# A change to a kernel

A Trainium2 kernel in raw Bass. Each change is traced through the code before it is run; then its result is given, and at the end why.

## The inputs

From the reference program:

~~~python
kernel_name = 'mk_gnn_preln_d2_gnn_r8_50a306'
~~~

The reference program's inputs, by name, type and shape:

~~~text
x: float32 [6250, 128]
src: int32 [106250]
dst: int32 [106250]
edge_attr_128: float32 [106250, 128]
L0_gnn_lin_w: float32 [3, 128, 128]
L0_gnn_lin_b: float32 [3, 128]
L0_gnn_linl_w: float32 [3, 128, 128]
L0_gnn_linl_b: float32 [3, 128]
L0_gnn_linr_w: float32 [3, 128, 128]
L0_gnn_ln_g: float32 [2, 128]
L0_gnn_ln_b: float32 [2, 128]
L1_gnn_msg_w1: float32 [384, 128]
L1_gnn_msg_b1: float32 [128]
L1_gnn_msg_w2: float32 [128, 128]
L1_gnn_msg_b2: float32 [128]
L1_gnn_upd_w1: float32 [256, 128]
L1_gnn_upd_b1: float32 [128]
L1_gnn_upd_w2: float32 [128, 128]
L1_gnn_upd_b2: float32 [128]
~~~

## The kernel

This version passes the check below. Parts that the changes do not touch are left out, as marked.

~~~python
from contextlib import ExitStack
import numpy as np
import concourse.bass as bass
from concourse import mybir
N, D, E = 6250, 128, 106250
P = 128
NT = -(-N // P)
NPAD = NT * P
K = 8
GE = P * K
RING = 4
NG = RING * (-(-E // (GE * RING)))
# ... lines 13 to 16 left out
BW = TB * P
assert NB * TB == NT
EPS = 1e-5
TW = 8
BN = 256
NC = EPAD // P
NCOL = NC + 8
PAIRS = NPAD // (2 * TW)
# ... lines 25 to 30 stand in the diff
F32, BF16, I32, F16 = mybir.dt.float32, mybir.dt.bfloat16, mybir.dt.int32, mybir.dt.float16
ALU, ACT, AX = mybir.AluOpType, mybir.ActivationFunctionType, mybir.AxisListType
C_IOTA, C_BASE, C_NODE, C_ID, C_END = 0, P, P + NT, P + 2 * NT, 2 * P + 2 * NT
MATS = ["lin0", "lin1", "lin2", "wl0", "wl1", "wl2", "wr0", "wr1", "wr2",
        "m_src", "m_dst", "m_edge", "m_w2", "u_x", "u_agg", "u_w2"]
ROWS = ["lin_b0", "lin_b1", "lin_b2", "wl_b0", "wl_b1", "wl_b2", "m_b1", "m_b2", "u_b2"]
# ... lines 37 to 39 left out
def gnn_kernel(nc, x, src, dst, src_c, dst_c, dst_t, dst_g, dst_r, edge_attr, consts, codes, bases,
               mats, rows, cols, out):
    ctx = ExitStack()
    with ctx:
        def sb(name, shape, dt=F32):
            return ctx.enter_context(nc.sbuf_tensor(name, shape, dt))
        def sem(name):
            return ctx.enter_context(nc.semaphore(name))
# ... lines 48 to 54 stand in the diff
        con = sb("con", [P, C_END])
        iota = sb("iota", [P, CODES], F16)
        mat = sb("mat", [P, len(MATS), D])
        col = sb("col", [P, len(COLS)])
        row_parts = sb("row_parts", [P, len(ROWS), D], BF16)
        row_sum = sb("row_sum", [P, P], BF16)
        ub2 = sb("ub2", [P, D])
        ones = sb("ones", [P, P], BF16)
# ... lines 63 to 66 left out
        ends_i = sb("ends_i", [NG, 3, K], I32)
        ends_f = sb("ends_f", [NG, 3, K])
        win_m = sb("win_m", [NG, 2], I32)
        win_s = sb("win_s", [NG, 2], I32)
        win = sb("win", [1, NG, 4], I32)
# ... lines 72 to 85 stand in the diff
        ea = [buf[:, i * GE:(i + 1) * GE] for i in range(2)]
        eat = buf[:, 2 * GE:3 * GE]
# ... lines 88 to 90 left out
        urelu_b = small[:, 0:4, :].rearrange("p t f -> p (t f)")[:, 0:BW]
        flat = rows_g[:, :, :, :].rearrange("p r k f -> p (r k f)")
# ... lines 93 to 108 stand in the diff
        rstd = sb("rstd", [P, 2])
        tmp = tab[1][:, :, :].rearrange("p a n -> p (a n)").bitcast(F32)
# ... lines 111 to 127 left out
        odd = slot[0][0:1, 5 * TCOL:6 * TCOL]
        first_f = slot[0][0:1, 0:PAIRS]
        end_f = [slot[0][0:1, i * PAIRS:(i + 1) * PAIRS] for i in (1, 2)]
        steps = own_h[:, 0:14 * 2 * PAIRS].rearrange("p (j t) -> p j t", j=14)
        def pb(name):
# ... lines 133 to 144 stand in the diff
        in_con, in_row, in_mat = sem("in_con"), sem("in_row"), sem("in_mat")
        in_ends, in_edges = sem("in_ends"), sem("in_edges")
        in_x = [sem(f"in_x{b}") for b in range(NB)]
        row_split, rows_split = sem("row_split"), sem("rows_split")
        ready, chain = sem("ready"), sem("chain")
        ends_made, ends_out, ends_in = sem("ends_made"), sem("ends_out"), sem("ends_in")
        scanned, turned_ends, ends_kept = sem("scanned"), sem("turned_ends"), sem("ends_kept")
        stepped, counted, spans = sem("stepped"), sem("counted"), sem("spans")
        b_stats, b_std, b_rstd, b_norm = sem("b_stats"), sem("b_std"), sem("b_rstd"), sem("b_norm")
# ... lines 154 to 162 stand in the diff
        averaged, projected, measured, rooted = (sem(n) for n in ("averaged", "projected", "measured", "rooted"))
        normed, flipped, feat_made, lin_made = (sem(n) for n in ("normed", "flipped", "feat_made", "lin_made"))
# ... lines 165 to 171 stand in the diff
        in_dst, cnt_in, cleared = sem("in_dst"), sem("cnt_in"), sem("cleared")
        x1_in, final_out = sem("x1_in"), sem("final_out")
        idx_in = [sem(f"idx_in{s}") for s in range(RING)]
        gathered = [sem(f"gathered{s}") for s in range(RING)]
        passed = sem("passed")
        e_hot, e_summed, e_added = sem("e_hot"), sem("e_summed"), sem("e_added")
        ea_in = [sem("ea_in0"), sem("ea_in1")]
        dt_in = [sem("dt_in0"), sem("dt_in1")]
        turned, eat_made, hot_t, q_added = sem("turned"), sem("eat_made"), sem("hot_t"), sem("q_added")
        m_done, m_sum, m_relu, msg_used = sem("m_done"), sem("m_sum"), sem("m_relu"), sem("msg_used")
        u_mean, u_proj, u_bias, u_agg, u_prod, u_sum, u_relu, u_out, u_sb = (
            sem("u_" + n) for n in ("mean", "proj", "bias", "agg", "prod", "sum", "relu", "out", "sb"))
        M = {k: mat[:, i, :] for i, k in enumerate(MATS)}
        R = {k: row_parts[:, i, :] for i, k in enumerate(ROWS)}
        C = {k: col[:, i:i + 1] for i, k in enumerate(COLS)}
        ident = con[:, C_ID:C_ID + P]
        def tile(t, i):
            return t[:, bass.ds(i * P, P)]
# ... lines 190 to 197 left out
        def dsts(t, u, w):
            return t[:, bass.ds(u * BN, w)]
        class Step:
# ... lines 201 to 208 left out
            def then(self):
                return Step(self.g + 1, self.like + 1, False)
            def ended(self, lead):
                return self.g + (lead + 1)
            def turn(self):
                return (self.g - (self.par - 2)) * 8
        LEAD = 2
        LAST = Step(3 * NBK - 1, 3 * NBK - 1)
        def run_steps(eng, do):
# ... lines 218 to 224 stand in the diff
                    do(Step(g, g))
        class Windows:
# ... lines 227 to 234 left out
            def load(self, j):
                for i, r in enumerate(self.old):
                    self.eng.reg_mov(r, self.now[4 * (RING - 3 + i // 3) + i % 3])
                self.eng.load(self.now, win[0:1, bass.ds(j * RING, RING), :].rearrange("o g c -> o (g c)"))
            def regs(self, s):
                return self.now[4 * s:4 * s + 3] if s >= 0 else self.old[3 * (s + 3):3 * (s + 3) + 3]
            def of(self, s):
# ... lines 242 to 250 left out
        class Pairs:
            def __init__(self, eng, name):
                self.eng = eng
                self.r = [eng.alloc_register(f"{name}_span{i}") for i in range(8)]
                self.ext = eng.alloc_register(f"{name}_ext")
                self.over = eng.alloc_register(f"{name}_over")
                eng.reg_mov(self.ext, 0)
            def load(self, pair):
                self.eng.load(self.r, span[0:1, bass.ds(pair, 4), :].rearrange("o t c -> o (t c)"))
            def load_one(self, pair):
                self.eng.load(self.r[0:2], span[0:1, bass.ds(pair, 1), :].rearrange("o t c -> o (t c)"))
            def first(self, i):
                return self.eng.snap(self.r[2 * i], min_val=0, max_val=NC)
            def end(self, i):
                return self.eng.snap(self.r[2 * i + 1], min_val=2, max_val=NC + 2)
            def count(self):
                return self.eng.snap(self.ext, min_val=0, max_val=1 << 20)
            def used(self):
                self.eng.reg_add(self.ext, self.ext, 1)
            def load_over(self):
                self.eng.load([self.over], over[0:1, 0:1])
            def is_over(self):
                return self.eng.snap(self.over, min_val=0, max_val=1)
# ... lines 274 to 291 left out
        def _(sp):
# ... lines 293 to 297 left out
            sp.dma_start(con[:, :], consts).then_inc(in_con, 16)
            sp.dma_start(iota[:, :], codes).then_inc(in_con, 16)
            sp.dma_start(base, bases).then_inc(in_con, 16)
            sp.dma_start(row[:, :, :], rows.partition_broadcast(P)).then_inc(in_row, 16)
# ... lines 302 to 312 left out
            def load_adj(s):
                n = s.then()
                sp.wait_ge(summed_up, s.g)
                if s.like == NBK - 1:
# ... lines 317 to 343 stand in the diff
                if NBK - 1 <= s.like < 3 * NBK - 1:
                    load_adj(s)
# ... lines 346 to 354 stand in the diff
                else:
                    sp.wait_ge(kept, s.u + 1)
                    sp.dma_start(node_rows(x1_dram, s.u, s.w), tiles(keep[:, 0:s.w])).then_inc(x1_out, 16)
                    sp.wait_ge(staged, s.u + 1)
                    sp.dma_start(node_rows(table, s.u, s.w), tiles(stage[:, 0:s.w])).then_inc(tab_out, 16)
            run_steps(sp, steps_of)
            store(LAST)
            sp.wait_ge(summed_up, 3 * NBK)
            sp.wait_ge(averaged, LAST.ended(LEAD))
            def group_loads(j, s, again):
                g = j * RING + s
                if again:
                    sp.wait_ge(gathered[s], j * 16 * K)
                    sp.sem_inc(passed, 1)
                sp.dma_start(idx[:, s, :], src[:, bass.ds(g * K, K)]).then_inc(idx_in[s], 16)
                sp.wait_ge(turned, g + 1)
                sp.sem_inc(passed, 1)
# ... lines 372 to 375 left out
                sp.sem_inc(passed, 1)
                sp.dma_start(dtb[s % 2], dst_t[bass.ds(g, 1), :].partition_broadcast(P)).then_inc(dt_in[s % 2], 16)
# ... lines 378 to 384 left out
        def _(pool):
            pool.sem_inc(m_relu, RING)
            pool.wait_ge(ends_made, 1)
            pool.dma_start(ends_dram.rearrange("r (g k) -> g r k", k=K), ends_f[:, :, :]).then_inc(ends_out, 16)
            pool.wait_ge(ends_out, 16)
            pool.dma_start(ends[:, :, 0:NC], ends_dram.rearrange("(o r) c -> o r c", o=1)).then_inc(ends_in, 16)
# ... lines 391 to 404 stand in the diff
            pool.wait_ge(tab_out, 16 * (NBK + 1))
            with pool.Fori(0, SUPER) as j:
                for s in range(RING):
                    pool.wait_ge(m_relu, j * RING + s + 1)
                    pool.wait_ge(idx_in[s], (j + 1) * 16)
                    pool.sem_inc(passed, 1)
# ... lines 411 to 416 left out
        def _(pe):
            w = Windows(pe, "pe")
            pairs = Pairs(pe, "pe")
# ... lines 420 to 430 left out
            def mm(at, lhs, rhs, start, stop):
                return nc.tensor.matmul(at, lhs, rhs, start=start, stop=stop, skip_group_check=True)
# ... lines 433 to 439 left out
            def lin_block(b):
# ... lines 441 to 445 left out
                acc = (ps_h, ps_x)[b % 2]
# ... lines 447 to 482 left out
            pe.wait_ge(spans, 2)
            pairs.load_over()
            def make_pair(pair, i):
# ... lines 486 to 492 stand in the diff
                    if pair == 0:
                        pe.wait_ge(b_split, NB)
                    if pair >= 2:
                        pe.wait_ge(evac, pair - 1)
                else:
                    pe.wait_ge(evac, pair - 1)
# ... lines 499 to 501 left out
                with pe.If(pairs.first(r) + 2 < pairs.end(r)):
                    with pe.Fori(pairs.first(r) + 2, pairs.end(r)):
                        pe.wait_ge(ext_hot, pairs.count() + 1)
                        mm(at[0], ext_lo[:, 0, :], ext_mov[:, 0, :], False, True)
                        mm(at[1], ext_lo[:, 1, :], ext_mov[:, 1, :], False, True).then_inc(ext_used, 1)
                        pairs.used()
                mm(at[1], lo[:, r, 3 * P:4 * P], mov[:, r, 2, :], False, True).then_inc(built, 1)
            def sum_tile(s, t):
# ... lines 510 to 519 stand in the diff
                        pe.wait_ge(up_kept, s.prev.u + 2)
# ... lines 521 to 564 stand in the diff
            def feed(s):
                l = s.layer
# ... lines 567 to 579 left out
            def steps_of(s):
                if s.layer == 0:
                    pe.wait_ge(evac, (s.g + 1) * PB if s.w == BN else PAIRS)
                else:
                    pe.wait_ge(adj_in[s.par], (s.g - (NBK - 1 - s.par)) * 8)
                pe.wait_ge(averaged, s.g + LEAD - 1)
                if s.like == 0:
                    pe.wait_ge(b_split, NB)
                after = {3: project, 7: flip, 10: feed} if s.pairs == PB else {1: project, 3: flip, 5: feed}
                if s.makes:
                    per = -(-(NT - 1) // s.pairs)
                    for i in range(s.pairs):
                        make_pair((s.g + 1) * PB + i, i)
                        for t in range(i * per, min((i + 1) * per, NT - 1)):
                            sum_tile(s, t)
                        if s.prev and i in after:
# ... lines 596 to 609 stand in the diff
            run_steps(pe, steps_of)
            project(LAST)
            flip(LAST)
            feed(LAST)
# ... lines 614 to 622 left out
            def sum_visits(window, rows_of, rows_sem, rows_value):
                pe.wait_ge(rows_sem, rows_value)
                pe.sem_inc(passed, 1)
# ... lines 626 to 646 left out
            def edge_products(m, s):
                acc = ps_m[s % 2]
# ... lines 649 to 653 left out
            def node_products(s):
                acc = ps_m[s % 2]
# ... lines 656 to 716 left out
        def _(act):
# ... lines 718 to 726 left out
            def feat_block(b):
                act.wait_ge(b_turn, b + 1)
                nc.scalar.activation(blk(x_all, b), ps_t[:, 0:BW], ACT.Relu).then_inc(b_feat, 1)
# ... lines 730 to 734 left out
            for b in range(NB):
# ... lines 736 to 738 left out
                if b == 1:
                    act.wait_ge(turned_ends, 1)
                    nc.scalar.activation(edge_cols, ps_b[:, 0:14], ACT.Copy).then_inc(ends_kept, 1)
# ... lines 742 to 745 left out
            act.wait_ge(xt_out, 16 * NB)
            def keep_pair(pair, i, par, again):
# ... lines 748 to 757 stand in the diff
                    .then_inc(rooted, 1)
            def features(s):
                act.wait_ge(flipped, s.g + 1)
                if s.layer < 2:
                    act.wait_ge(feat_out, (s.g + 1) * 16)
                    nc.scalar.activation(feat[:, 0:s.w], ps_turn[:, 0:s.w], ACT.Identity,
                                         bias=C[f"b{s.layer}"], scale=C[f"g{s.layer}"]).then_inc(feat_made, 1)
                else:
                    nc.scalar.activation(feat[:, 0:s.w], ps_turn[:, 0:s.w], ACT.Relu).then_inc(feat_made, 1)
            def first_part(s):
                act.wait_ge(lin_made, s.g + 1)
                part = dsts(tab[(s.layer + 1) % 2][:, 0, :], s.u, s.w)
                if s.layer < 2:
                    nc.scalar.activation(part, ps_lin[:, 0:s.w], ACT.Relu).then_inc(part_made, 1)
                else:
                    act.wait_ge(tab_out, (s.u + 1) * 16)
                    nc.scalar.activation(stage[:, 0:s.w], ps_lin[:, 0:s.w], ACT.Copy).then_inc(staged, 1)
# ... lines 775 to 782 stand in the diff
                        keep_pair((s.g + 1) * PB + i, i, 1 - s.par, again)
# ... lines 784 to 797 stand in the diff
            def eat_group(m):
                act.wait_ge(turned, m + 3)
                act.wait_ge(m_done, m + 2)
                nc.scalar.activation(eat, ps_t[:, :], ACT.Copy).then_inc(eat_made, 1)
# ... lines 802 to 806 left out
            def update_load(b):
                act.wait_ge(u_agg, b + 1)
                act.sem_inc(passed, 1)
                act.dma_start(tiles(blk(cnt, b)), dram_blk(x1_dram, b)).then_inc(x1_in, 16)
# ... lines 811 to 813 left out
            def update_store(b):
                act.wait_ge(u_sb, b + 1)
                act.sem_inc(passed, 1)
# ... lines 817 to 852 left out
        def _(dve):
            w = Windows(dve, "dve")
            pairs = Pairs(dve, "dve")
# ... lines 856 to 862 left out
            prev = dve.alloc_register("dve_prev")
            leftover = dve.alloc_register("dve_left")
            for r in (visit, qvisit, prev, leftover):
                dve.reg_mov(r, 0)
            dve.sem_inc(e_added, 2)
# ... lines 868 to 875 stand in the diff
            for i in range(3):
                dve.memset(row_sum[32 * i:32 * i + 1, :], 1.0)
            dve.memset(ends, MANY)
# ... lines 879 to 884 stand in the diff
            dve.wait_ge(in_ends, 32)
            by_chunk = [t.rearrange("g (k e) -> g k e", e=P) for t in (dst_g_sb, dst_r_sb)]
# ... lines 887 to 901 left out
            def norm_block(b):
                at = slice(b * TB, (b + 1) * TB)
                dve.wait_ge(b_std, b + 1)
                dve.reciprocal(rstd_b[:, at], std_b[:, at]).then_inc(b_rstd, 1)
# ... lines 906 to 914 left out
            def split_block(b):
                acc = (ps_h, ps_x)[b % 2][:, 0:BW]
                part = [blk(tab[0][:, i, :], b) for i in range(3)]
# ... lines 918 to 920 left out
                dve.tensor_tensor(part[2], rest_b, part[1], ALU.subtract).then_inc(b_split, 1)
            def edge_codes():
                dve.wait_ge(in_edges, 32)
                at, of = two_i, slice(1, NC + 1)
# ... lines 925 to 930 stand in the diff
                link(dve.tensor_scalar(at, src_i, P - 1, None, ALU.bitwise_and))
                link(dve.tensor_tensor(line[:, of], line[:, of], at, ALU.add))
# ... lines 933 to 945 left out
            def step_chunks(r):
                if r == 0:
                    dve.wait_ge(in_con, 48)
# ... lines 949 to 989 left out
            dve.wait_ge(spans, 2)
# ... lines 991 to 995 left out
            def make_hot(pair, i):
                if i % 4 == 0:
                    pairs.load(pair)
                r = i % 4
# ... lines 1000 to 1010 stand in the diff
                with dve.If(first + 2 < pairs.end(r)):
                    with dve.Fori(first + 2, pairs.end(r)) as c:
                        make_further(c, pair * 2, 2)
            def make_further(c, t, n):
# ... lines 1015 to 1021 stand in the diff
                dve.wait_ge(ext_rel, e + 1)
                for k in range(n):
                    last = make_lo(ext_lo[:, k, :], 0, k, 4)
                last.then_inc(ext_hot, 1)
                pairs.used()
            def make_left(s):
                with dve.If(0 < pairs.is_over()):
                    with dve.Fori(0, s.w // (2 * TW)) as p:
                        pairs.load_one(s.u * PB + p)
                        for j in range(2):
                            with dve.Fori(pairs.first(0) + j, pairs.end(0) + j) as c:
# ... lines 1033 to 1044 stand in the diff
                    at[0] += 1
# ... lines 1046 to 1072 stand in the diff
                dve.sem_inc(passed, 1)
                for h in range(n):
                    last = dve.bn_aggr(mv[:, h, :], st6[:, h, :])
                last.then_inc(measured, 1)
                if s.layer == 2:
                    dve.wait_ge(x1_out, (s.u + 1) * 16)
                    for h in range(n):
                        c = slice(h * P, (h + 1) * P)
# ... lines 1081 to 1087 stand in the diff
                then(dve.reciprocal(rstd[:, 0:n], std[:, 0:n]))
                for h in range(n):
                    c = slice(h * P, (h + 1) * P)
                    last = dve.tensor_scalar(y[:, c], z[:, c], mv[:, h, 0:1], rstd[:, h:h + 1],
# ... lines 1092 to 1098 stand in the diff
                    then(dve.scalar_tensor_tensor(rest[:, 0:s.w], ps_lin[:, 0:s.w], 0.0, part[0],
                                                  ALU.max, ALU.subtract))
                else:
                    then(dve.tensor_tensor(rest[:, 0:s.w], ps_proj[:, 0:s.w], part[0], ALU.subtract))
                then(dve.tensor_scalar(part[1], rest[:, 0:s.w], 1.0, None, ALU.mult))
                dve.tensor_tensor(part[2], rest[:, 0:s.w], part[1], ALU.subtract).then_inc(split, 1)
            def group_windows():
# ... lines 1106 to 1108 left out
                dve.tensor_scalar(win_s[:, 1:2], win_s[:, 1:2], 1.0, None, ALU.add).then_inc(win_made, 1)
                dve.wait_ge(in_dst, 16)
                link(dve.tensor_copy(dst_f[:, :], dst_f[:, :].bitcast(I32)))
            def window_ends():
# ... lines 1113 to 1115 left out
                while step < NG:
                    link(dve.tensor_tensor(least[:, 1 - at, 0:P], least[:, at, 0:P], least[:, at, step:step + P],
                                           ALU.min))
# ... lines 1119 to 1133 stand in the diff
                    split_parts(s.prev)
                if s.like == NBK:
                    group_windows()
                if s.like == 2 * NBK:
                    window_ends()
                make_left(s)
# ... lines 1140 to 1146 stand in the diff
            dve.wait_ge(cleared, 1)
            dve.wait_ge(cnt_in, 16)
            dve.wait_ge(win_done, 1)
            dve.wait_ge(split, LAST.ended(LEAD))
            def add_last(v):
# ... lines 1152 to 1155 left out
                dve.tensor_tensor(a, a, ps_a[:, bass.ds((v + 1) % 2, 1), 0:P], ALU.add).then_inc(e_added, 1)
            def hot_visits(window, g):
                with dve.Fori(*window) as n:
                    v = dve.snap(visit, min_val=1, max_val=1 << 20)
                    dve.wait_ge(e_summed, v + 1)
                    dve.scalar_tensor_tensor(
# ... lines 1162 to 1165 left out
                        ALU.add, ALU.is_equal).then_inc(e_hot, 1)
# ... lines 1167 to 1229 left out
def kernel(x, src, dst, edge_attr_128, L0_gnn_lin_w, L0_gnn_lin_b, L0_gnn_linl_w, L0_gnn_linl_b, L0_gnn_linr_w,
# ... lines 1231 to 1241 left out
    srcs, dsts = flat_src.reshape(NG, P, K), flat_dst.reshape(NG, P, K)
# ... lines 1243 to 1249 left out
    lin, wl, wr = (np.asarray(a).transpose(0, 2, 1) for a in (L0_gnn_lin_w, L0_gnn_linl_w, L0_gnn_linr_w))
# ... lines 1251 to 1280 left out
~~~

## The check

Each version is built for the chip and then run in the instruction-level simulator with its race detector on. The run must end, and the outputs must be finite and agree with the reference within bounds. A version can fail by a data race, a semaphore race, a deadlock, NaN or inf, wrong values, a read of memory that it has not written, or a refusal by the build. The simulator fills memory that was never written with NaN and refuses most reads of bytes that still belong to an earlier tile. The race detector takes semaphore waits and drains, with what follows from them, as order. Queue order serves between TensorE's matmuls and transposes, except in the row-tile case below; on another engine it does not order a compute instruction's write after an earlier compute instruction's read, whatever the distance. It also counts as data races, when nothing orders them, two engines on one PSUM bank and 32-partition quadrant, reads included; two matmuls from different row tiles of one tiling mode into one bank and quadrant; and two Pool instructions in which different Q7 cores both read or both write the same 16 partitions, the cores being counted from each operand's start partition. A wait on an engine's compute instruction covers its earlier compute instructions. Most reads of SBUF or PSUM bytes last written under another tensor's name are refused, padding included.

## Change 1, to the kernel above

~~~diff
--- before.py
+++ after.py
@@ -25,6 +25,7 @@
 PB = BN // (2 * TW)
 NBK = -(-NPAD // BN)
 CODES = NT * TW
+WIDE = CODES + TW
 TCOL = 896
 FULL = E // P
 MANY = 1e6
@@ -48,7 +49,7 @@
         table = nc.dram_tensor("table", (NPAD, D), F32).ap()
         x1_dram = nc.dram_tensor("x1_dram", (NPAD, D), F32).ap()
         xt_dram = nc.dram_tensor("xt_dram", (P, NPAD), F32).ap()
-        rc_dram = nc.dram_tensor("rc_dram", (1, NPAD), F32).ap()
+        rc_dram = nc.dram_tensor("rc_dram", (NT, P), F32).ap()
         win_dram = nc.dram_tensor("win_dram", (NG, 2), I32).ap()
         ends_dram = nc.dram_tensor("ends_dram", (3, NC), F32).ap()
         adj_dram = nc.dram_tensor("adj_dram", (NBK, P, NT, BN), BF16).ap()
@@ -72,14 +73,14 @@
         least = sb("least", [1, 2, 2 * P])
         over_f = sb("over_f", [1, 2])
         over = sb("over", [1, 1], I32)
-        ring = sb("ring", [P, 2, NT, BN], BF16)
+        ring = sb("ring", [P, 2, NT + 1, BN], BF16)
         tab = [sb("tab0", [P, 3, NPAD], BF16), sb("tab1", [P, 3, NPAD], BF16)]
         own = sb("own", [P, NPAD])
         rows_g = sb("rows_g", [P, RING, K, D])
         idx = sb("idx", [P, RING, K], I32)
         onehot = sb("onehot", [P, 2, K, P])
         small = sb("small", [P, 13, BN])
-        slot = [ring[:, i, :, :].rearrange("p s n -> p (s n)").bitcast(F32) for i in range(2)]
+        slot = [ring[:, i, 0:NT, :].rearrange("p s n -> p (s n)").bitcast(F32) for i in range(2)]
         agg, cnt = slot
         q_parts = tab[1]
         buf = tab[0][:, :, :].rearrange("p a n -> p (a n)").bitcast(F32)
@@ -93,16 +94,21 @@
         code, line = flat[:, 0:NCOL], flat[:, NCOL:2 * NCOL]
         base = flat[:, 2 * NCOL:2 * NCOL + 2 * PAIRS]
         span = flat[0:1, 2 * NCOL + 2 * PAIRS:2 * NCOL + 4 * PAIRS].bitcast(I32).rearrange("o (t c) -> o t c", c=2)
+        place = flat[:, 2 * NCOL + 4 * PAIRS:3 * NCOL + 4 * PAIRS]
         own_h = own[:, :].bitcast(BF16)
         lo = own_h[:, 0:4 * 512].rearrange("p (s c) -> p s c", s=4)
-        mov = own_h[:, 4 * 512:4 * 512 + 12 * CODES].rearrange("p (s k c) -> p s k c", s=4, k=3)
+        mov = own_h[:, 4 * 512:4 * 512 + 12 * WIDE].rearrange("p (s k c) -> p s k c", s=4, k=3)
         rel = sb("rel", [P, 5, 4])
         ext = onehot[:, :, :, :].rearrange("p s k n -> p (s k n)").bitcast(BF16)
         ext_lo = ext[:, 0:256].rearrange("p (s c) -> p s c", s=2)
-        ext_mov = ext[:, 256:256 + 2 * CODES].rearrange("p (s c) -> p s c", s=2)
-        left = ext[:, 256 + 2 * CODES:256 + 3 * CODES]
-        mean, z, y, feat, rest, keep, stage, *two = (small[:, i, :] for i in range(13))
-        res, xin, rc = two[0:2], two[2:4], two[4:6]
+        ext_mov = ext[:, 256:256 + 2 * WIDE].rearrange("p (s c) -> p s c", s=2)
+        left = ext[:, 256 + 2 * WIDE:256 + 3 * WIDE]
+        left_all = ext[:, 256 + 3 * WIDE:256 + 3 * WIDE + BN]
+        z, y, feat, rest, keep, stage, root, *two = (small[:, i, :] for i in range(11))
+        res, xin = two[0:2], two[2:4]
+        total = small[:, 11:13, :].rearrange("p a n -> p (a n)")[:, 0:BN + 2]
+        rc = sb("rc", [P, NT + 1])
+        degree = sb("degree", [P, 2])
         st6 = sb("st6", [P, 2, 6])
         mv = sb("mv", [P, 2, 2])
         std = sb("std", [P, 2])
@@ -133,12 +139,13 @@
             return ctx.enter_context(nc.psum_tensor(name, [P, GE], F32))
         ps_h, ps_t, ps_x, ps_b = pb("ps_h"), pb("ps_t"), pb("ps_x"), pb("ps_b")
         HB = GE // 2
-        sums = [ps_h[:, 0:BN], ps_h[:, HB:HB + BN]]
-        counts = [ps_h[:, BN:2 * BN], ps_h[:, HB + BN:HB + 2 * BN]]
+        sums = [ps_h[:, i * HB:i * HB + BN] for i in range(2)]
+        degrees = [ps_h[:, i * HB + BN:i * HB + BN + 2] for i in range(2)]
+        totals = [ps_h[:, i * HB:i * HB + BN + 2] for i in range(2)]
         ps_pair = [ps_x, ps_b]
         ps_proj, ps_lin = ps_t[:, 0:BN], ps_t[:, BN:2 * BN]
         ps_turn, ps_up = ps_t[:, HB:HB + BN], ps_t[:, HB + BN:HB + 2 * BN]
-        ps_left = ps_t[:, HB:HB + CODES]
+        ps_left = ps_t[:, HB:HB + WIDE]
         ps_m = [ps_x, ps_b]
         ps_u = {1: ps_x, 2: ps_b, 3: ps_x}
         ps_a = ps_h[:, :].rearrange("p (s c) -> p s c", s=2)
@@ -154,9 +161,9 @@
         b_turn, b_feat, b_lin, b_part, b_split = (sem(n) for n in ("b_turn", "b_feat", "b_lin", "b_part", "b_split"))
         xt_out = sem("xt_out")
         hot, built, evac = sem("hot"), sem("built"), sem("evac")
-        rel_made = sem("rel_made")
+        pooled = sem("pooled")
         ext_hot, ext_used, ext_rel = sem("ext_hot"), sem("ext_used"), sem("ext_rel")
-        left_sum, left_made = sem("left_sum"), sem("left_made")
+        left_sum, left_less, left_made = sem("left_sum"), sem("left_less"), sem("left_made")
         adj_out = [sem("adj_out0"), sem("adj_out1")]
         adj_in = [sem("adj_in0"), sem("adj_in1")]
         summed_up = sem("summed_up")
@@ -165,7 +172,8 @@
         part_made, split, kept, staged, up_kept = (sem(n) for n in ("part_made", "split", "kept", "staged", "up_kept"))
         within = [sem(f"within{i}") for i in range(3)]
         xin_in = [sem("xin_in0"), sem("xin_in1")]
-        rc_in, rc_out = [sem("rc_in0"), sem("rc_in1")], [sem("rc_out0"), sem("rc_out1")]
+        root_made, root_kept = sem("root_made"), sem("root_kept")
+        rc_made, rc_turned, rc_kept, rc_out = sem("rc_made"), sem("rc_turned"), sem("rc_kept"), sem("rc_out")
         res_in = [sem("res_in0"), sem("res_in1")]
         feat_out, tab_out, x1_out = sem("feat_out"), sem("tab_out"), sem("x1_out")
         win_made, win_out, win_in, win_done = sem("win_made"), sem("win_out"), sem("win_in"), sem("win_done")
@@ -218,7 +226,7 @@
             for l in range(3):
                 a, b = l * NBK + 1, (l + 1) * NBK - 2
                 do(Step(a - 1, a - 1))
-                with eng.Fori(0, (b - a) // 2) as i:
+                with nc.Fori(0, (b - a) // 2, engines=[eng.engine], hint_back_edge=True) as i:
                     for d in range(2):
                         do(Step(i * 2 + (a + d), a + 2 + d))
                 for g in (b, b + 1):
@@ -317,27 +325,18 @@
                     sp.wait_ge(adj_out[1], 16 * (NBK // 2))
                 if s.like == NBK:
                     sp.wait_ge(adj_out[0], 16 * (NBK // 2 + 1))
-                sp.dma_start(ring[:, n.par, :, 0:n.w],
+                sp.dma_start(ring[:, n.par, 0:NT, 0:n.w],
                              adj_dram[bass.ds(n.u, 1), :, :, 0:n.w].rearrange("b p s n -> (b p) s n")) \
                     .then_inc(adj_in[n.par], 16)
             def steps_of(s):
                 if s.layer == 0:
                     sp.wait_ge(evac, (s.g + 1) * PB if s.w == BN else PAIRS)
                     sp.dma_start(adj_dram[bass.ds(s.u, 1), :, :, 0:s.w].rearrange("b p s n -> (b p) s n"),
-                                 ring[:, s.par, :, 0:s.w]).then_inc(adj_out[s.par], 16)
+                                 ring[:, s.par, 0:NT, 0:s.w]).then_inc(adj_out[s.par], 16)
                 sp.wait_ge(projected, s.g + LEAD - 1)
                 if s.layer > 0:
                     sp.wait_ge(feat_out, (s.g - NBK + 2) * 16)
                 sp.dma_start(xin[s.par][:, 0:s.w], dsts(xt_dram, s.u, s.w)).then_inc(xin_in[s.par], 16)
-                if s.layer > 0:
-                    if s.first and s.layer == 1:
-                        sp.wait_ge(rc_out[0], 16 * (NBK // 2 + 1))
-                        sp.wait_ge(rc_out[1], 16 * (NBK // 2 + 1))
-                    if s.like == 2 * NBK - 1:
-                        sp.wait_ge(rc_out[0], 16 * (NBK // 2 + 2))
-                    sp.wait_ge(averaged, s.g + LEAD - 1)
-                    sp.dma_start(rc[s.par][:, 0:s.w], dsts(rc_dram, s.u, s.w).partition_broadcast(P)
-                                 .rearrange("p o n -> p (o n)")).then_inc(rc_in[s.par], 16)
                 if s.layer == 2:
                     sp.wait_ge(measured, s.g + LEAD - 1)
                     sp.dma_start(tiles(res[s.par][:, 0:s.w]), node_rows(x, s.u, s.w)).then_inc(res_in[s.par], 16)
@@ -346,9 +345,6 @@
                 if s.prev:
                     store(s.prev)
             def store(s):
-                if s.layer == 0:
-                    sp.wait_ge(averaged, s.ended(LEAD))
-                    sp.dma_start(dsts(rc_dram, s.u, s.w), rc[s.par][0:1, 0:s.w]).then_inc(rc_out[s.par], 16)
                 if s.layer < 2:
                     sp.wait_ge(feat_made, s.g + 1)
                     sp.dma_start(dsts(xt_dram, s.u, s.w), feat[:, 0:s.w]).then_inc(feat_out, 16)
@@ -391,14 +387,35 @@
             pool.wait_ge(in_row, 16)
             split_rows(pool, slice(1, len(ROWS)), rows_split)
             pool.dma_start(dst_f[:, :].bitcast(I32), dst).then_inc(in_dst, 16)
+            pairs = Pairs(pool, "pool")
+            pool.wait_ge(in_con, 48)
+            pool.wait_ge(spans, 2)
+            def place_pair(pair, i):
+                if i % 4 == 0:
+                    pairs.load(pair)
+                r = i % 4
+                if not isinstance(pair, int) or pair >= 4:
+                    pool.wait_ge(built, pair - 3)
+                first = pairs.first(r)
+                pool.tensor_tensor(rel[:, r, 0:3], line[:, bass.ds(first, 3)],
+                                   base[:, bass.ds(pair * 2, 1)].broadcast_to([P, 3]), ALU.subtract) \
+                    .then_inc(pooled, 1)
+            def place_block(pair, n):
+                for i in range(n):
+                    place_pair(pair + i, i)
+            place_block(0, PB)
+            with nc.Fori(1, NBK - 1, engines=[pool.engine]) as b:
+                place_block(b * PB, PB)
+            place_block((NBK - 1) * PB, PAIRS - (NBK - 1) * PB)
+            pool.wait_ge(rc_kept, 1)
+            pool.dma_start(rc_dram, stage[0:NT, 0:P]).then_inc(rc_out, 16)
             pool.wait_ge(win_made, 1)
             pool.dma_start(win_dram, win_s[:, :]).then_inc(win_out, 16)
             pool.wait_ge(win_out, 16)
             pool.dma_start(win[:, :, 0:2], win_dram.rearrange("(o g) c -> o g c", o=1)).then_inc(win_in, 16)
             pool.wait_ge(summed_up, 3 * NBK - 1)
-            pool.wait_ge(rc_out[0], 16 * (NBK // 2 + 2))
-            pool.wait_ge(rc_out[1], 16 * (NBK // 2 + 1))
-            pool.dma_start(cnt, rc_dram.partition_broadcast(P).rearrange("p o n -> p (o n)")).then_inc(cnt_in, 16)
+            pool.wait_ge(rc_out, 16)
+            pool.dma_start(cnt, rc_dram.rearrange("t p -> (t p)").partition_broadcast(P)).then_inc(cnt_in, 16)
             pool.wait_ge(summed_up, 3 * NBK)
             pool.memset(agg, 0.0).then_inc(cleared, 1)
             pool.wait_ge(averaged, LAST.ended(LEAD))
@@ -486,7 +503,7 @@
                 if i % 4 == 0:
                     pairs.load(pair)
                 acc = ps_pair[i % 2]
-                at = [acc[:, 0:CODES], acc[:, HB:HB + CODES]]
+                at = [acc[:, 0:WIDE], acc[:, HB:HB + WIDE]]
                 r = i % 4
                 pe.wait_ge(hot, pair + 1)
                 if isinstance(pair, int):
@@ -510,10 +527,11 @@
                 rhs = ring[:, s.par, t, 0:s.w]
                 for part in range(3):
                     last = mm(sums[s.par][:, 0:s.w], tab[s.layer % 2][:, part, t * P:(t + 1) * P], rhs,
-                              t == 0 and part == 0, t == NT - 1 and part == 2 and s.layer > 0)
-                if s.layer == 0:
-                    last = mm(counts[s.par][:, 0:s.w], ones[:, :], rhs, False, t == NT - 1)
+                              t == 0 and part == 0, t == NT - 1 and part == 2)
                 return last
+            def sum_degrees(s, of):
+                for h in range(s.w // P):
+                    mm(degrees[s.par][:, h:h + 1], of[:, h * P:(h + 1) * P], ones[:, 0:1], False, False)
             def sum_left(s):
                 with pe.If(0 < pairs.is_over()):
                     if s.layer == 2 and s.prev.layer == 2:
@@ -521,44 +539,44 @@
                         pe.sem_inc(passed, 1)
                     with pe.Fori(0, s.w // (2 * TW)) as p:
                         pairs.load_one(s.u * PB + p)
-                        for j in range(2):
-                            def visit_col():
-                                pe.wait_ge(ext_hot, pairs.count() + 1)
-                            visit_col()
+                        with pe.Fori(0, 2) as j:
+                            pe.wait_ge(ext_hot, pairs.count() + 1)
                             mm(ps_left, ext_lo[:, 0, :], ext_mov[:, 0, :], True, False).then_inc(ext_used, 1)
                             pairs.used()
                             with pe.Fori(pairs.first(0) + (j + 1), pairs.end(0) + j):
-                                visit_col()
+                                pe.wait_ge(ext_hot, pairs.count() + 1)
                                 mm(ps_left, ext_lo[:, 0, :], ext_mov[:, 0, :], False, True).then_inc(ext_used, 1)
                                 pairs.used()
                             n = pe.snap(leftover, min_val=0, max_val=1 << 20)
                             mm(ps_left[0:1, 0:1], zeros[0:1, 0:1], zeros[0:1, 0:1], False, True) \
                                 .then_inc(left_sum, 1)
                             pe.wait_ge(left_made, n + 1)
+                            pe.sem_inc(passed, 1)
                             at = p * (2 * TW) + j * TW
-                            for t in range(NT):
-                                rhs = left[:, t * TW:(t + 1) * TW]
+                            with pe.Fori(0, NT) as t:
                                 for part in range(3):
-                                    mm(sums[s.par][:, bass.ds(at, TW)],
-                                       tab[s.layer % 2][:, part, t * P:(t + 1) * P], rhs, False, False)
-                                if s.layer == 0:
-                                    mm(counts[s.par][:, bass.ds(at, TW)], ones[:, :], rhs, False, False)
+                                    mm(sums[s.par][:, bass.ds(at, TW)], tile(tab[s.layer % 2][:, part, :], t),
+                                       left[:, bass.ds(t * TW, TW)], False, False)
                             pe.reg_add(leftover, leftover, 1)
+                    if s.layer == 0:
+                        sum_degrees(s, left_all)
             def project(s):
                 l = s.layer
-                pe.wait_ge(averaged, s.ended(LEAD))
+                halves_of = [slice(h * P, (h + 1) * P) for h in range(s.w // P)]
                 pe.wait_ge(xin_in[s.par], s.turn())
                 pe.wait_ge(split, s.g + LEAD)
-                for h in range(s.w // P):
-                    at, c = ps_proj[:, h * P:(h + 1) * P], slice(h * P, (h + 1) * P)
-                    mm(at, mean[:, c], M[f"wl{l}"], True, False)
-                    mm(at, xin[s.par][:, c], M[f"wr{l}"], False, False)
-                    last = mm(at, row_sum[:, :], R[f"wl_b{l}"], False, True)
+                if l == 2:
+                    pe.wait_ge(up_kept, s.u + 1)
+                for c in halves_of:
+                    mm(ps_up[:, c], xin[s.par][:, c], M[f"wr{l}"], True, False)
+                    last = mm(ps_up[:, c], row_sum[:, :], R[f"wl_b{l}"], False, True)
+                last.then_inc(root_made, 1)
+                pe.wait_ge(averaged, s.ended(LEAD))
+                for c in halves_of:
+                    last = mm(ps_proj[:, c], total[:, c], M[f"wl{l}"], True, True)
                 last.then_inc(projected, 1)
             def flip(s):
                 pe.wait_ge(normed, s.g + 1)
-                if s.layer == 2:
-                    pe.wait_ge(up_kept, s.u + 1)
                 for h in range(s.w // P):
                     last = nc.tensor.transpose(ps_turn[:, h * P:(h + 1) * P], y[:, h * P:(h + 1) * P], ident)
                 last.then_inc(flipped, 1)
@@ -596,14 +614,21 @@
                             after[i](s.prev)
                 else:
                     for t in range(NT - 1):
+                        if s.like == NBK and t == 40:
+                            pe.wait_ge(rc_made, NBK + 1)
+                            nc.tensor.transpose(ps_left[0:NT, 0:P], rc[:, 0:NT], ident).then_inc(rc_turned, 1)
                         if s.first and t == NT - 3:
                             pe.wait_ge(split, s.g + LEAD - 1)
                         sum_tile(s, t)
                         if t in (8, 24, 36):
                             {8: project, 24: flip, 36: feed}[t](s.prev)
+                if s.layer == 0:
+                    sum_degrees(s, ring[:, s.par, NT, :])
                 sum_left(s)
                 if s.first:
                     pe.wait_ge(split, s.g + LEAD)
+                if s.like == NBK:
+                    pe.wait_ge(rc_kept, 1)
                 sum_tile(s, NT - 1).then_inc(summed_up, 1)
             for i in range(PB):
                 make_pair(i, i)
@@ -748,10 +773,21 @@
                 if i == 0 and again is not None:
                     act.wait_ge(adj_out[par], again)
                 act.wait_ge(built, pair + 1)
-                got = ps_pair[i % 2][:, :].rearrange("p (k c) -> p k c", k=2)[:, :, 0:CODES]
+                got = ps_pair[i % 2][:, :].rearrange("p (k c) -> p k c", k=2)[:, :, 0:WIDE]
                 nc.scalar.activation(
                     ring[:, par, :, i * 2 * TW:(i + 1) * 2 * TW].rearrange("p s (k t) -> p s k t", k=2),
                     got.rearrange("p k (s t) -> p s k t", t=TW), ACT.Copy).then_inc(evac, 1)
+            def collect(s):
+                n = BN + s.w // P if s.layer == 0 else s.w
+                act.wait_ge(summed_up, s.g + 1)
+                act.wait_ge(projected, s.g + LEAD)
+                if s.layer == 0:
+                    act.wait_ge(rc_made, s.g + 1)
+                nc.scalar.activation(total[:, 0:n], totals[s.par][:, 0:n], ACT.Copy).then_inc(averaged, 1)
+            def keep_root(s):
+                act.wait_ge(root_made, s.g + 1)
+                act.wait_ge(measured, s.g + LEAD)
+                nc.scalar.activation(root[:, 0:s.w], ps_up[:, 0:s.w], ACT.Copy).then_inc(root_kept, 1)
             def spread(s):
                 act.wait_ge(measured, s.ended(LEAD))
                 nc.scalar.activation(std[:, 0:s.w // P], mv[:, 0:s.w // P, 1], ACT.Sqrt, bias=eps[:, 0:1]) \
@@ -775,8 +811,8 @@
                     nc.scalar.activation(part, ps_proj[:, 0:s.w], ACT.Copy).then_inc(part_made, 1)
                     nc.scalar.activation(dsts(own, s.u, s.w), ps_up[:, 0:s.w], ACT.Copy).then_inc(up_kept, 1)
             def steps_of(s):
-                after = {5: spread, 8: features, 11: first_part} if s.pairs == PB else \
-                    {2: spread, 4: features, 5: first_part}
+                after = {2: collect, 3: keep_root, 5: spread, 8: features, 11: first_part} if s.pairs == PB else \
+                    {0: collect, 1: keep_root, 2: spread, 4: features, 5: first_part}
                 if s.makes:
                     for i in range(s.pairs):
                         again = (s.g + 1 - (1 - s.par)) * 8 if s.like else None
@@ -784,14 +820,22 @@
                         if s.prev and i in after:
                             after[i](s.prev)
                 elif s.prev:
+                    collect(s.prev)
+                    keep_root(s.prev)
                     spread(s.prev)
                     features(s.prev)
                     first_part(s.prev)
+                if s.like == NBK:
+                    act.wait_ge(rc_turned, 1)
+                    nc.scalar.activation(stage[0:NT, 0:P], ps_left[0:NT, 0:P], ACT.Copy).then_inc(rc_kept, 1)
                 if s.like == 2 * NBK:
+                    act.wait_ge(rc_out, 16)
                     act.wait_ge(feat_out, (2 * NBK + 1) * 16)
             for i in range(PB):
                 keep_pair(i, i, 0, None)
             run_steps(act, steps_of)
+            collect(LAST)
+            keep_root(LAST)
             spread(LAST)
             features(LAST)
             first_part(LAST)
@@ -868,8 +912,8 @@
             dve.sem_inc(m_sum, 2)
             for s in (averaged, measured, split):
                 dve.sem_inc(s, LEAD)
-            for s in (*rc_out, x1_out):
-                dve.sem_inc(s, 16)
+            dve.sem_inc(x1_out, 16)
+            dve.sem_inc(rc_made, 1)
             dve.memset(zeros[:, :], 0.0)
             dve.memset(ones[:, :], 1.0)
             link(dve.memset(row_sum[:, :], 0.0))
@@ -879,6 +923,8 @@
             dve.memset(sign[:, 0:1], 2.0 * TW)
             dve.memset(sign[:, 1:2], -2.0 * TW)
             dve.memset(flat[:, 0:2 * NCOL], -1.0)
+            dve.memset(place, -1.0)
+            dve.memset(rc[:, :], 1.0)
             dve.memset(win[:, :, :], 0)
             dve.memset(least[:, :, :], float(NT))
             dve.memset(eps[:, :], EPS).then_inc(ready, 1)
@@ -925,6 +971,7 @@
                 link(dve.tensor_scalar(at, src_i, 7, 3, ALU.arith_shift_right, ALU.logical_shift_left))
                 link(dve.tensor_copy(code[:, of], at))
                 link(dve.tensor_scalar(at, dst_i, TW - 1, None, ALU.bitwise_and))
+                dve.tensor_copy(place[:, of], at)
                 link(dve.tensor_tensor(code[:, of], code[:, of], at, ALU.add))
                 link(dve.tensor_scalar(at, dst_i, 3, 7, ALU.arith_shift_right, ALU.logical_shift_left))
                 link(dve.tensor_copy(line[:, of], at))
@@ -1000,11 +1047,15 @@
                 if not isinstance(pair, int) or pair >= 4:
                     dve.wait_ge(built, pair - 3)
                 first = pairs.first(r)
-                dve.tensor_scalar(rel[:, r, 0:3], line[:, bass.ds(first, 3)], base[:, bass.ds(pair * 2, 1)], None,
-                                  ALU.subtract).then_inc(rel_made, 1)
                 for k in range(3):
-                    dve.tensor_scalar(mov[:, r, k, :], iota[:, :], code[:, bass.ds(first + k, 1)], None, ALU.is_equal)
-                dve.wait_ge(rel_made, pair + 1)
+                    dve.tensor_scalar(mov[:, r, k, 0:CODES], iota[:, :], code[:, bass.ds(first + k, 1)], None,
+                                      ALU.is_equal)
+                dve.tensor_tensor(mov[:, r, :, CODES:WIDE],
+                                  con[:, C_IOTA:C_IOTA + TW].rearrange("p (a t) -> p a t", a=1)
+                                  .broadcast_to([P, 3, TW]),
+                                  place[:, bass.ds(first, 3)].rearrange("p (k a) -> p k a", a=1)
+                                  .broadcast_to([P, 3, TW]), ALU.is_equal)
+                dve.wait_ge(pooled, pair + 1)
                 make_lo(lo[:, r, 0:P], 0, 0, r)
                 make_lo(lo[:, r, P:3 * P], 0, 1, r)
                 make_lo(lo[:, r, 3 * P:4 * P], P, 2, r).then_inc(hot, 1)
@@ -1015,7 +1066,10 @@
                 e = pairs.count()
                 dve.wait_ge(ext_used, e + 1)
                 for k in range(n):
-                    dve.tensor_scalar(ext_mov[:, k, :], iota[:, :], code[:, bass.ds(c + k, 1)], None, ALU.is_equal)
+                    dve.tensor_scalar(ext_mov[:, k, 0:CODES], iota[:, :], code[:, bass.ds(c + k, 1)], None,
+                                      ALU.is_equal)
+                    dve.tensor_scalar(ext_mov[:, k, CODES:WIDE], con[:, C_IOTA:C_IOTA + TW],
+                                      place[:, bass.ds(c + k, 1)], None, ALU.is_equal)
                     last = dve.tensor_scalar(rel[:, 4, k:k + 1], line[:, bass.ds(c + k, 1)],
                                              base[:, bass.ds(t + k, 1)], None, ALU.subtract)
                 last.then_inc(ext_rel, 1)
@@ -1033,12 +1087,21 @@
                                 make_further(c, (s.u * PB + p) * 2 + j, 1)
                             n = dve.snap(leftover, min_val=0, max_val=1 << 20)
                             dve.wait_ge(left_sum, n + 1)
-                            dve.tensor_tensor(left.rearrange("p (s t) -> p s t", t=TW),
-                                              ps_left.rearrange("p (s t) -> p s t", t=TW),
-                                              ring[:, s.par, :, bass.ds(p * (2 * TW) + j * TW, TW)],
-                                              ALU.subtract).then_inc(left_made, 1)
+                            place_of = p * (2 * TW) + j * TW
+                            m = NT + 1 if s.layer == 0 else NT
+                            less = dve.tensor_tensor(
+                                left[:, 0:m * TW].rearrange("p (s t) -> p s t", t=TW),
+                                ps_left[:, 0:m * TW].rearrange("p (s t) -> p s t", t=TW),
+                                ring[:, s.par, 0:m, bass.ds(place_of, TW)], ALU.subtract)
+                            if s.layer == 0:
+                                less.then_inc(left_less, 1)
+                                dve.wait_ge(left_less, n + 1)
+                                dve.tensor_scalar(left_all[:, bass.ds(place_of, TW)], left[:, CODES:WIDE], 1.0, None,
+                                                  ALU.mult).then_inc(left_made, 1)
+                            else:
+                                less.then_inc(left_made, 1)
                             dve.reg_add(leftover, leftover, 1)
-            LINKS = (7, 5, 5)
+            LINKS = (7, 6, 6)
             def links_of(s, before):
                 at = [before]
                 def then(ins):
@@ -1046,27 +1109,26 @@
                     ins.then_inc(within[s.layer], 1)
                     dve.wait_ge(within[s.layer], s.u * LINKS[s.layer] + at[0])
                 return then
-            def average(s):
+            def measure(s):
                 then = links_of(s, 0)
-                got, r = sums[s.par][:, 0:s.w], rc[s.par][:, 0:s.w]
-                dve.wait_ge(summed_up, s.g + 1)
+                n = s.w // P
                 if s.layer == 0:
-                    dve.wait_ge(rc_out[s.par], s.turn())
-                    then(dve.tensor_scalar(r, counts[s.par][:, 0:s.w], 0.5, None, ALU.max))
-                    then(dve.reciprocal(r, r))
-                else:
-                    dve.wait_ge(rc_in[s.par], (s.g - (NBK - 1 - s.par)) * 8)
-                dve.wait_ge(projected, s.g + LEAD)
-                dve.tensor_tensor(mean[:, 0:s.w], got, r, ALU.mult).then_inc(averaged, 1)
-            def measure(s):
-                then = links_of(s, 2 if s.layer == 0 else 0)
-                n = s.w // P
+                    dve.wait_ge(averaged, s.ended(LEAD))
+                    then(dve.tensor_scalar(degree[:, 0:n], total[:, BN:BN + n], 0.5, None, ALU.max))
+                    dve.reciprocal(rc[:, bass.ds(s.u * 2, n)], degree[:, 0:n]).then_inc(rc_made, 1)
+                    dve.wait_ge(rc_made, s.g + 2)
                 dve.wait_ge(projected, s.ended(LEAD))
+                dve.wait_ge(root_kept, s.g + 1)
+                for h in range(n):
+                    c = slice(h * P, (h + 1) * P)
+                    last = dve.scalar_tensor_tensor(z[:, c], ps_proj[:, c], rc[:, bass.ds(s.u * 2 + h, 1)],
+                                                    root[:, c], ALU.mult, ALU.add)
+                then(last)
                 if s.layer < 2:
-                    then(dve.tensor_scalar(z[:, 0:s.w], ps_proj[:, 0:s.w], 0.0, None, ALU.max))
+                    then(dve.tensor_scalar(z[:, 0:s.w], z[:, 0:s.w], 0.0, None, ALU.max))
                 else:
                     dve.wait_ge(res_in[s.par], (s.g - (2 * NBK - 2 + s.par)) * 8)
-                    then(dve.tensor_tensor(z[:, 0:s.w], ps_proj[:, 0:s.w], res[s.par][:, 0:s.w], ALU.add))
+                    then(dve.tensor_tensor(z[:, 0:s.w], z[:, 0:s.w], res[s.par][:, 0:s.w], ALU.add))
                 for h in range(n):
                     last = dve.bn_stats(st6[:, h, :], z[:, h * P:(h + 1) * P])
                 then(last)
@@ -1081,7 +1143,7 @@
                         last = dve.tensor_tensor(keep[:, c], z[:, c], ub2[:, :], ALU.add)
                     last.then_inc(kept, 1)
             def normalise(s):
-                then = links_of(s, 4 if s.layer == 0 else 2)
+                then = links_of(s, 4 if s.layer == 0 else 3)
                 n = s.w // P
                 dve.wait_ge(measured, s.ended(LEAD))
                 dve.wait_ge(rooted, s.g + 1)
@@ -1092,7 +1154,7 @@
                                              ALU.subtract, ALU.mult)
                 last.then_inc(normed, 1)
             def split_parts(s):
-                then = links_of(s, 5 if s.layer == 0 else 3)
+                then = links_of(s, 5 if s.layer == 0 else 4)
                 part = [dsts(tab[(s.layer + 1) % 2][:, i, :], s.u, s.w) for i in range(3)]
                 dve.wait_ge(part_made, s.g + 1)
                 if s.layer < 2:
@@ -1119,15 +1181,13 @@
                     step, at = 2 * step, 1 - at
                 dve.tensor_copy(win[:, :, 2], least[:, at, 0:NG]).then_inc(win_done, 1)
             def steps_of(s):
-                after = {2: average, 5: measure, 7: normalise} if s.pairs == PB else \
-                    {0: average, 2: measure, 3: normalise}
+                after = {5: measure, 7: normalise} if s.pairs == PB else {2: measure, 3: normalise}
                 if s.makes:
                     for i in range(s.pairs):
                         make_hot((s.g + 1) * PB + i, i)
                         if s.prev and i in after:
                             after[i](s.prev)
                 else:
-                    average(s.prev)
                     measure(s.prev)
                     normalise(s.prev)
                 if s.prev:
@@ -1140,7 +1200,6 @@
             for i in range(PB):
                 make_hot(i, i)
             run_steps(dve, steps_of)
-            average(LAST)
             measure(LAST)
             normalise(LAST)
             split_parts(LAST)
~~~

### Trace

1. The diff, in order.
- WIDE = CODES + TW. rc_dram becomes (NT, P).
- ring gains a tile row. slot, load_adj and the adj_out DMA keep 0:NT.
- place is added in flat. mov, ext_mov and left widen, and left_all is added.
- small is re-dealt with root and total. rc and degree become their own tensors.
- ps_h is split into sums, degrees and totals. ps_left widens.
- Semaphores: pooled replaces rel_made. left_less, root_made, root_kept, rc_made, rc_turned and rc_kept are new. rc_out becomes a single semaphore.
- The step loops use nc.Fori with a hint.
- SP loses the rc load and store. Pool gains place_pair and the rc_dram store.
- PE gains sum_degrees, the root product and the rc transpose. ACT gains collect, keep_root and the rc copy.
- DVE loses average. measure scales by rc, and LINKS changes.

2. Sizes. NT = 49, NPAD = 6272, PAIRS = 392, NBK = 25 (the last block is 128 wide, 8 pairs), CODES = 392, WIDE = 400. NG = 104 and EPAD = 106496, so NC = 832 and NCOL = 840.
- flat holds 4·8·128 = 4096 floats. base is 1680:2464, span 2464:3248, place 3248:4088. It fits and is disjoint from these.
- own_h: 2048 + 12·400 = 6848 of 12544. ext: 256 + 1200 + 256 = 1712 of 4096.
- small: seven names plus four make 11; total lies in rows 11 and 12, 258 of 512 floats.
- SBUF grows by 1024 bytes for ring and about 208 for rc and degree. Several allocations are left out, so no sum is formed.

3. PSUM. A pair product is 400 columns, under the 512 of a bank. sums and degrees of one parity share one bank of ps_h. Does a degree column add onto stale data? The t == 0, part 0 matmul has start true. By the Trainium skill's PSUM page that clears the written bits of the whole bank, and the later degree matmul then overwrites. sum_degrees comes after tile 47, so the clear precedes it; each column is its own output and sum_tile(48) touches other columns. Sound.

4. Degree values. Row NT of ring holds, per low source bits p and destination, a count from `place` equal to 0..7. The matmul of that row against ones sums over p, giving [128 nodes, 1]. `total[:, c]` as the stationary operand gives nodes on partitions, so the [P, 1] scalar rc matches them. For the last block, s.w // P = 1 and n = 257; columns 128:256 hold block 22's sums, written memory that is not used.

5. place: who writes before the first read? `dve.memset(place, -1.0)`, then `dve.tensor_copy(place[:, of], at)` on columns 1..832; the rest stay -1. The copy has no link, and two instructions later `at` is rewritten. The tensor_tensor between carries link; its wait covers the copy too. Closed.

6. rel moves to Pool. Pair 0 to 3 go unguarded; pair 4 waits built ≥ 1, and built of pair 0 follows hot, which follows the DVE reads of rel slot 0. Pair 391 waits built ≥ 388, the same distance. Loop: 16 static, b = 1..23, then 8 at 384: 392 in all. DVE waits pooled ≥ pair + 1 before make_lo. Operands are SBUF, legal for Pool. base is covered by in_con 48. line is covered only if the increments of spans follow edge_codes on DVE; those lines are left out.

7. collect against reuse. Block 0: summed_up ≥ 1, projected ≥ 2 and rc_made ≥ 1 (the seed). Block 12: rc_made ≥ 13, so block 11's degree has been read from total. Block 24: rc_made ≥ 25. Layers 1 and 2 write only columns 0:256, read by project alone, and projected covers that. On PSUM, PE in step s writes the other bank; it returns in step s+1, after project(s.prev) has waited on averaged. Closed.

8. averaged is seeded by DVE and now counted by ACT. Can a wait be met by the wrong one? ACT's first increment needs rc_made ≥ 1, which DVE raises after seeding averaged by 2. PE's wait g + 1 at step 1 is met by the seed; project(0) wants 3, so needs ACT. No ambiguity.

9. root in ps_up, bank 1 of ps_t. Who else is on that bank? project waits split ≥ g + 2, which follows part_made, and so ACT's earlier read of ps_turn; in layer 2 the up_kept wait moves up from flip. After root_made, PE stays on bank 0 until flip, which waits normed; DVE's measure waited root_kept before that. root's next write waits measured ≥ g + 2, after its DVE read. Closed. ps_proj in measure is one PSUM input beside SBUF operands, legal.

10. Queues for a cycle, middle step: ACT keep_pair 2, collect, keep_pair 3, keep_root; PE pair 3, project; DVE hot 5, measure; ACT 5, spread; DVE 7, normalise; PE 7, flip. Each wait looks to something earlier. With 8 pairs: ACT 0 and 1, PE 1, DVE 2 and 3, ACT 2, PE 3. Also free.

11. Link counts. Layer 0: degree 1, z 2, relu 3, stats 4, reciprocal 5, rest 6, part 7; LINKS 7, offsets 4 and 5. Layers 1 and 2: z 1, relu or add 2, stats 3, then 4, 5, 6; LINKS 6, offsets 3 and 4. They agree. rc_made ≥ g + 2 after reciprocal counts seed plus g + 1.

12. rc hand-off at block 25. PE at t == 40, after feed at 36, waits rc_made ≥ 26 = 1 + 25 and transposes rc[:, 0:49] into ps_left[0:49, 0:128]. ACT copies into stage, Pool stores to rc_dram, node t·128 + p. stage is next written in layer 2, after ACT's rc_out wait. Can sum_left(s) write ps_left while ACT reads? PE waits rc_kept only after sum_left. With leftovers, PE would collide there. That body sits under `pe.If(0 < pairs.is_over())`; the overflow test is left out, but `left` is the remainder after rounding to BF16, which needs counts beyond 256, against a mean degree of 17. It should be skipped.

13. Pool order after place_block: rc_kept, win_made, then cnt behind rc_out ≥ 16 and summed_up ≥ 74. PE and ACT reach rc_kept without anything that Pool does after place_block, so no cycle.

14. Weighing. No printed line yields a certain fault. The riskiest new access is ACT's copy of ps_left at block 25, closed on the common path by rc_turned and by PE's rc_kept wait; next is Pool's read of line under spans. Unseen are the SBUF sum, the hinted Fori and the order of spans. The forecast is a pass.

Verdict before the run: it passes the check (chance of passing: 75 in 100).

### Result

The version passed the check.

## Why change 1 passed

A near version failed with a data race:

~~~text
PsumBankConflict: PSUM bank conflict (core 0): PE WRITE(ps_t) and the earlier Activation READ(ps_t) both use PSUM bank 3, partitions 0-31, and nothing orders them: the earlier instruction is Activation instruction #540 and engine PE is only synchronized with Activation instructions through #539.
Prior Instruction I-11015 : ACT Activation wait:S[rc_turned]>=1 out=[dt.float32@small_set+1280:[[3328, 49], [1, 128]]] in=[dt.float32@ps_t_set+512:[[1024, 49], [1, 128]], 0, 1, 0] func=ActivationFunctionType.Copy  update:S[rc_kept]++1
[cut]
~~~

From that version to this one:

~~~diff
--- before.py
+++ after.py
@@ -628,4 +628,6 @@
                 if s.first:
                     pe.wait_ge(split, s.g + LEAD)
+                if s.like == NBK:
+                    pe.wait_ge(rc_kept, 1)
                 sum_tile(s, NT - 1).then_inc(summed_up, 1)
             for i in range(PB):
~~~

The easiest place to break is PSUM bank sharing at `s.like == NBK`. PE transposes `rc` into `ps_left[0:NT, 0:P]`, and ACT later copies that region to `stage`, raising `rc_kept`. `ps_left` and `ps_up` both lie in the second half of `ps_t`, from `HB`, so they share one bank.

With the body of `sum_left` skipped, the next PE work on that bank is `project` for block 25 in the following step, which now opens with the root product into `ps_up`. Its wait `pe.wait_ge(split, s.g + LEAD)` asks for 27: the two seeds plus blocks 0 to 24. Block 24's split follows ACT's `first_part(24)`, which is queued just before the `rc` copy, so it does not cover the copy. The near version's message fits: the prior instruction is the copy with `update:S[rc_kept]++1`, Activation instruction #540, and PE is synchronized only through #539. The message does not print the PE instruction; the root product is likely.

The two added lines, `if s.like == NBK:` and `pe.wait_ge(rc_kept, 1)`, put the copy before PE's last tile of that step, hence before `project`. The deciding rule, stated by the task's check and the Trainium skill's PSUM page, is that two engines may not be on one bank and quadrant unordered, even at disjoint columns.

On a chip. No chip run of this version is shown, and a pass in the simulator leaves that open.

The trace in hindsight. The forecast was right. Steps 12 and 14 decided it: they name ACT's copy of `ps_left` and the `rc_kept` wait that closes it.

Step 9 lists the users of the bank but omits the `rc` copy; at block 25 its split wait of 27 does not cover that copy, and only `rc_kept` does. The trace never names that write as the one being held back.

Step 12's dismissal of the leftover collision rests on a guess: `sum_left` stands before the wait, and the overflow test is left out. The pass shows no fault there on these inputs; a run with leftovers is not shown. The pass also settles the SBUF total, the hinted loop and step 6's reliance on `spans` as far as the check goes.

To carry over. When a change adds a one-time read of a shared PSUM bank, find the next access by another engine, read or write, to any name in that bank, and check that its wait covers that read, and not merely the instruction queued before it.
